# A change to a kernel

A Trainium2 kernel in raw Bass. Each change is traced through the code before it is run; then its result is given, and at the end why.

## The inputs

The reference program's inputs, by name, type and shape:

~~~text
L0_attn_x: float32 [2, 2048, 256]
L0_attn_Wq: float32 [256, 256]
L0_attn_bq: float32 [256]
L0_attn_Wk: float32 [256, 256]
L0_attn_bk: float32 [256]
L0_attn_Wv: float32 [256, 256]
L0_attn_bv: float32 [256]
L0_attn_Wo: float32 [256, 256]
L0_attn_bo: float32 [256]
L0_ffn_wqkv: float32 [2, 256, 1536]
L0_ffn_q_scale: float32 [2, 64]
L0_ffn_k_scale: float32 [2, 64]
L0_ffn_wo: float32 [2, 512, 256]
L0_ffn_ln_g: float32 [2, 256]
L0_ffn_ln_b: float32 [2, 256]
L0_ffn_w1: float32 [2, 256, 1364]
L0_ffn_b1: float32 [2, 1364]
L0_ffn_w2: float32 [2, 682, 256]
L0_ffn_b2: float32 [2, 256]
~~~

## The kernel

This version passes the check below. Parts that the changes do not touch are left out, as marked.

~~~python
from contextlib import ExitStack
import concourse.bass as bass
import numpy as np
from concourse import mybir
F32 = mybir.dt.float32
BF16 = mybir.dt.bfloat16
F32R = mybir.dt.float32r
ACT = mybir.ActivationFunctionType
ALU = mybir.AluOpType
AX = mybir.AxisListType
P = 128
B, T, C = 2, 2048, 256
NT = B * T // P
TB = T // P
H1, D1 = 16, 16
NH = B * H1
NC = C // P
# ... lines 18 to 25 left out
GROUP = 4
QKV_LEAD = 4
SPLIT_ROWS = 3 * D1
# ... lines 29 to 33 left out
HALF = 256
# ... lines 35 to 43 left out
CHUNK = 8
# ... lines 45 to 48 left out
class Stacks:
    def __init__(self, nc, ctx, qk_dram):
        sb = lambda n, s, d=F32: ctx.enter_context(nc.sbuf_tensor(n, s, d))
        sem = nc.alloc_semaphore
# ... lines 53 to 62 left out
class Division:
    def __init__(self, nc, ctx, stacks):
        sem = nc.alloc_semaphore
# ... lines 66 to 86 left out
def project_phase(nc, ins, x_sb, VO, qk_dram, ident, stacks, qkT_stored):
    with ExitStack() as ctx:
        sb = lambda n, s, d=F32: ctx.enter_context(nc.sbuf_tensor(n, s, d))
        ps = lambda n, s, d=F32: ctx.enter_context(nc.psum_tensor(n, s, d))
        sem = nc.alloc_semaphore
        HD = D1 // 2
# ... lines 93 to 99 left out
        cos_sb = sb("cos1_sb", [P, TB, HD])
        sin_sb = sb("sin1_sb", [P, TB, 2, HD])
# ... lines 102 to 127 left out
        LOW_ROW = 32
# ... lines 129 to 134 left out
        exists = lambda v: 0 <= v < NT
# ... lines 136 to 138 left out
        def _(sp):
# ... lines 140 to 142 left out
            for g in range(NT // GROUP):
                b, tokens = g * GROUP // TB, slice(g * GROUP % TB * P, (g * GROUP % TB + GROUP) * P)
                sp.wait_ge(qkT_split, GROUP * (g + 1))
                for part, tile in enumerate((hiT, loT)):
                    for c in range(4):
                        heads = slice(b * H1 + c % 2 * (H1 // 2), b * H1 + (c % 2 + 1) * (H1 // 2))
                        rows = qk_dram[c // 2, part, heads].rearrange("h d t -> (h d) t")
# ... lines 150 to 159 left out
        def _(dve):
            for t in steps:
# ... lines 162 to 170 left out
                if t == -1:
                    dve.wait_ge(w_rounded, 2)
                    nc.vector.tensor_tensor(w_lo[:], w_sb, w_hi[:], ALU.subtract)
                    rows = slice(LOW_ROW, LOW_ROW + 32)
# ... lines 175 to 205 left out
        def _(pool):
# ... lines 207 to 217 left out
            def negate(i):
                n, start, stop = Q_MINUS_PIECES[i]
                rows = slice(0, SPLIT_ROWS)
# ... lines 221 to 283 left out
        def _(act):
# ... lines 285 to 288 left out
            for t in steps:
# ... lines 290 to 297 left out
                if t == -2:
# ... lines 299 to 301 left out
                    nc.scalar.copy(bias_parts[:], bias_sb[:]).then_inc(w_rounded, 1)
                if exists(t):
# ... lines 304 to 307 left out
                    nc.scalar.copy(qk[:, s], psQK[:, s]).then_inc(qk_copied, 1)
                    nc.scalar.copy(V1[:, b * H1:(b + 1) * H1, t % TB, :], psV[:, s, 0:C].rearrange("p (h d) -> p h d", h=H1)).then_inc(v_copied, 1)
                if exists(t - 2):
# ... lines 311 to 315 left out
                    nc.scalar.copy(hiT[:, g % 2, :, at * P:(at + 1) * P], psR[:, v % 2].rearrange("p (c t) -> p c t", c=4)).then_inc(qkT_rounded, 1)
def make_mask(nc, pool, mask_sb):
# ... lines 318 to 320 left out
    for keys in (slice(0, P), slice(2 * P, 3 * P)):
# ... lines 322 to 325 left out
def attention_phase(nc, ins, division, VO, mask_sb, weights, ident, load_output_weights, stacks, qkT_stored):
    with ExitStack() as ctx:
        sb = lambda n, s, d=F32: ctx.enter_context(nc.sbuf_tensor(n, s, d))
# ... lines 329 to 339 stand in the diff
        m_rows = sb("m_rows", [2 * TB, P], F32R)
        o_stage = sb("o_stage", [P, 2, 512])
# ... lines 342 to 346 left out
        consts_made = sem("consts_made")
        for_max_loaded, for_scores_loaded, q_minus_made = stacks.for_max_loaded, stacks.for_scores_loaded, stacks.q_minus_made
        rows_loaded = [sem(f"rows_loaded{slot}") for slot in range(BODY)]
        head_begun, rows_copied = sem("head_begun"), sem("rows_copied")
        act_filled, act_emptied = sem("act_bank_filled"), sem("act_bank_emptied")
        dve_filled, dve_emptied = sem("dve_unit_filled"), sem("dve_unit_emptied")
        pv_done, pv_copied, v_made = (sem(n) for n in ("pv_done", "pv_copied", "v_made"))
        head_max_made, m_high_made, m_parts_made = sem("head_max_made"), sem("m_high_made"), sem("m_parts_made")
# ... lines 355 to 385 left out
        def _(sp):
# ... lines 387 to 391 left out
            def move_outputs(n):
                c, place = n // CHUNK, n % CHUNK * D1
                sp.wait_ge(pv_copied, n + 1)
                for j in range(BLOCKS):
                    columns = slice(j * 512, (j + 1) * 512)
                    sp.dma_start(division.sums_dram[0, n:n + 1, columns], o_stage[VW * j + D1:VW * j + D1 + 1, n % 2]).then_inc(division.stored, 16)
                    sp.dma_start(outputs[place:place + D1, c, columns], o_stage[VW * j:VW * j + D1, n % 2]).then_inc(outputs_moved, 16)
            def prepare_weights(i):
                if 0 < i <= len(PIECES):
                    sp.wait_ge(weights.parts_split, i)
                    if i - 1 >= IN_PLACE:
                        width = weights.raw_piece(ins, i - 1).shape[-1]
                        for part, piece in enumerate((piece_hi, piece_lo)):
                            sp.dma_start(weights.stored_piece(i - 1, part), piece[:, 0:width].bitcast(F32)).then_inc(weights.parts_stored, 16)
                if i < len(PIECES):
                    source = weights.raw_piece(ins, i)
                    sp.dma_start(raw_piece[:, 0:source.shape[-1]], source).then_inc(weights.raw_loaded, 16)
# ... lines 409 to 412 left out
            for n in range(NH):
# ... lines 414 to 425 left out
                    division.spread_inverse(sp, n - 2)
                if n >= 1:
# ... lines 428 to 435 stand in the diff
            move_outputs(NH - 1)
            division.spread_inverse(sp, NH - 2)
# ... lines 438 to 440 left out
        def _(pool):
# ... lines 442 to 446 left out
            def maxima_and_values(n):
# ... lines 448 to 450 left out
                nc.gpsimd.tensor_tensor(out=m_parts[:, TB:2 * TB], in0=head_max[:], in1=m_parts[:, 0:TB], op=ALU.subtract).then_inc(m_parts_made, 1)
                nc.gpsimd.tensor_copy(v_ones[:, n % BODY, :, 0:D1], values[:, n]).then_inc(v_made, 1)
                pool.wait_ge(v_made, n + 1)
            def divide(c, j):
                columns = slice(j * 512, (j + 1) * 512)
                pool.wait_ge(division.inverse_loaded, 16 * CHUNK * (c + 1))
                pool.wait_ge(outputs_moved, 16 * BLOCKS * CHUNK * (c + 1))
                nc.gpsimd.tensor_tensor(out=outputs[:, c, columns], in0=outputs[:, c, columns], in1=inverse[:, columns], op=ALU.mult).then_inc(division.divided, 1)
            def split_piece(i):
                width = weights.raw_piece(ins, i).shape[-1]
# ... lines 461 to 467 stand in the diff
                        pool.wait_ge(weights.parts_stored, 32 * (i - IN_PLACE))
                pool.wait_ge(weights.raw_loaded, 16 * (i + 1))
                nc.gpsimd.tensor_copy(hi, raw).then_inc(weights.part_high_made, 1)
                pool.wait_ge(weights.part_high_made, i + 1)
                nc.gpsimd.tensor_tensor(out=lo, in0=raw, in1=hi, op=ALU.subtract).then_inc(weights.parts_split, 1)
            for n in range(NH):
                maxima_and_values(n)
                if 0 <= n - 2 < len(PIECES):
# ... lines 476 to 482 left out
        def _(pe):
# ... lines 484 to 513 left out
            def weigh(step, half):
# ... lines 515 to 520 left out
                columns = slice(half * HALF, (half + 1) * HALF)
# ... lines 522 to 526 left out
            def first_difference(t, k):
# ... lines 528 to 531 left out
                out, rows = for_act(2 * t + k), slice(0, SPLIT_ROWS)
# ... lines 533 to 632 left out
LAYERS = 2
H2, D2 = 8, 64
INNER = H2 * D2
HID = 682
HW = HID // P
HR = P // 2
HC = HW + 1
assert HID % P <= HR
W1_CHUNKS = 2 * HW + 1
W1_COLUMNS = W1_CHUNKS * P
NO_KEY, NO_SCORE = 1e30, 3e38
PAIRS = ((0, 2), (1, 3), (4, 6), (5, 7))
PLACE = {h: (j, u) for j, pair in enumerate(PAIRS) for u, h in enumerate(pair)}
BANKS = 8
# ... lines 647 to 653 stand in the diff
        sb = lambda n, s, d=F32: ctx.enter_context(nc.sbuf_tensor(n, s, d))
        sem = nc.alloc_semaphore
# ... lines 656 to 664 stand in the diff
        self.ln_b = sb("ln_b_sb", [P, LAYERS, NC])
        self.b1 = sb("b1_sb", [P, LAYERS, W1_CHUNKS])
# ... lines 667 to 691 stand in the diff
        eng.wait_ge(self.b2_copied, 16)
        eng.dma_start(self.b2, self.b2_dram.partition_broadcast(P)).then_inc(self.small_loaded, 16)
        for name, tile in (("ln_g", self.ln_g), ("ln_b", self.ln_b), ("b1", self.b1), ("b1", self.b1_dve)):
            eng.dma_start(tile[:], ins[name]).then_inc(self.small_loaded, 16)
    SMALL = 6 * 16
    def load_wo(self, eng, ins, l):
        eng.dma_start(self.wo[:], ins["wo2"][l].rearrange("(k p) n -> p k n", p=P)).then_inc(self.wo_loaded, 16)
# ... lines 699 to 714 stand in the diff
        sem = nc.alloc_semaphore
        def buffers_in(space):
            used = [0]
            def take(*shape):
                n = int(np.prod(shape))
                view = space[:, used[0]:used[0] + n]
                used[0] += n
                assert used[0] <= space.shape[1]
                names = "abcd"[:len(shape)]
# ... lines 724 to 732 stand in the diff
        qk, squares = by_a(outputs[:, 4, first_half]), by_a(outputs[:, 4, second_half])
        qk_rot = squares
# ... lines 735 to 738 left out
        tables_small = sb("tables_small3", [P, NC + 1, C])
# ... lines 740 to 746 left out
        qks_swapped = sb("qks_swapped", [P, LAYERS, 2, D2])
        xT_hi, xT_lo = in_k(4, NC, P + 1), in_k(4, NC, P + 1)
# ... lines 749 to 752 left out
        wo1_sb, bo1_sb = spare[:, 0:NC], spare[:, NC]
        hn = spare[:, NC]
        y = spare[:, 0:NC].rearrange("p k (v t) -> p k v t", v=2)
# ... lines 756 to 762 stand in the diff
        in_q = buffers_in(stacks.q[:].rearrange("p b t -> p (b t)")[:, 2 * NC * W1_COLUMNS:])
        x1_in = [space(2, C).bitcast(F32) for space in (in_q, in_k)]
        zeros = stacks.q_minus[0:1, OPENING - 1].bitcast(F32)
        bank = [ctx.enter_context(nc.psum_tensor(f"bank{b}", [P, 512], F32)) for b in range(BANKS)]
        S_BANK, QKV_BANK, PT_BANK, H_BANK = (4, 5, 6, 7), (4, 5, 6), (7, 3, 4, 5), (0, 1, 2, 7, 3, 4)
        O_BANK = (7, 3, 1, 0)
        HT_BANK, OT_BANK, Y_BANK, XT_BANK, F_BANK = 6, 5, 1, 2, (0, 3)
        qkT_bank = lambda v: (6, 0) if v else (6, 5)
        xT_done, qkv_done, S_done, hT_done, PT_done, H_done, oT_done, qkT_done, Y_done, F_done = (
            sem(f"{n}_done") for n in ("xT", "qkv", "S", "hT", "PT", "H", "oT", "qkT", "Y", "F"))
        exps_made, qk_copied, squares_made, v_copied, PT_by_act, y_made, gate_made, oT_copied, qT_copied, kT_copied, xT_rounded, out_normed = (
            sem(n) for n in ("exps3_made", "qk3_copied", "squares_made", "v3_copied", "PT_by_act", "y3_made", "gate_made", "oT_copied", "qT_copied",
                             "kT_copied", "xT3_rounded", "out_normed"))
        max_made, xT_split, rsums_made, normed_dve, cos_done, norm2_made, PT_by_dve, rot_made, rotary_done, x_mid_made = (
            sem(n) for n in ("max3_made", "xT3_split", "rsums3_made", "normed_by_dve", "cos3_done", "norm2_made", "PT_by_dve", "rot3_made", "rotary_done", "x_mid_made"))
        hstats_made, mv_made, hn_made, act_made, x_new, fstats_made, fmv_made, fnmr_made, scales_made, qscale_made = (
            sem(n) for n in ("hstats_made", "hmv_made", "hn_made", "act_made", "x_new", "fstats_made", "fmv_made", "fnmr_made", "scales_made", "qscale_made"))
        normed_pool, var_made, rstd_made, x_b2_made, sin_made, norm2_floor, rnorm_made, y_high_made, y_split, tables_made, fvar_made, frstd_made, out_made = (
            sem(n) for n in ("normed_by_pool", "var3_made", "hrstd_made", "x_b2_made", "sin3_made", "norm2_floor_made", "rnorm_made", "y_high_made", "y3_split",
                             "rotary_tables_made", "fvar_made", "frstd_made", "out_made"))
        columns_made = sem("constant_columns_made")
# ... lines 784 to 789 stand in the diff
        outputs_exist = lambda k: 0 <= k < PAIRS1
        joined = lambda k: slice(0 if outputs_exist(k) else 2, 4 if outputs_exist(k - 3) else 2)
        batch_of, first_of = lambda k: k // QUARTER % 2, lambda k: k // (2 * QUARTER) * 2 * QUARTER + k % QUARTER * 2
        x_of = lambda k: x_sb[:, batch_of(k) * TB + first_of(k):batch_of(k) * TB + first_of(k) + 2]
        def normed_with(v):
            t = position(v)
            return 2 * (t // (2 * QUARTER) * 2 * QUARTER + v % 2 * QUARTER + t % (2 * QUARTER) // 2) + t % 2 + 1
        steps = range(-1, TILES + 4)
        exists = lambda v: 0 <= v < TILES
        layer = lambda v: v // NT
        first = lambda v: v % NT < 2
        position = lambda v: v % NT // 2
        place = lambda v: v % 2 * TB + position(v)
        current = lambda v: v % 4 // 2
# ... lines 804 to 811 left out
        def _(sp):
# ... lines 813 to 821 left out
            def shift(v):
                s = v % 4
                sp.wait_ge(x_mid_made, v + 1)
# ... lines 825 to 831 stand in the diff
            for k in range(PAIRS1):
                b, t = batch_of(k), first_of(k)
# ... lines 834 to 841 stand in the diff
                    for f in range(2):
                        load_x1(f)
# ... lines 844 to 852 left out
            sp.wait_ge(out_stored, 16 * (NT // 2))
        @block.gpsimd
        def _(pool):
# ... lines 856 to 872 stand in the diff
                p4 = probs[j][:, :, block_slice(v).start * P:block_slice(v).stop * P]
                nc.gpsimd.tensor_tensor(out=p4, in0=p4, in1=rsums[:, j].unsqueeze(2).to_broadcast([P, 2, P * len(key_blocks(v))]), op=ALU.mult).then_inc(normed_pool, 1)
# ... lines 875 to 877 left out
            def add_b2(v):
                pool.wait_ge(x_mid_made, v + 1)
                nc.gpsimd.tensor_tensor(out=x_sb[:, place(v)], in0=x_mid[:, v % 4, 0:2].rearrange("p a c -> p (a c)"), in1=b2_sb[:, layer(v)], op=ALU.add).then_inc(x_b2_made, 1)
            def sines(v):
                pool.wait_ge(tables_made, 2 * (v // 2 + 1))
# ... lines 883 to 887 left out
                for lo, hi in ((0, D2 // 2), (D2 // 2, 0)):
                    last = nc.gpsimd.tensor_tensor(out=o4[:, :, :, lo:lo + D2 // 2], in0=q4[:, :, :, hi:hi + D2 // 2],
                                                   in1=sin_table[:, v // 2 % 2, :, lo:lo + D2 // 2].unsqueeze(2).to_broadcast([P, 2, H2, D2 // 2]), op=ALU.mult)
# ... lines 891 to 896 left out
            def split_y(v):
                p, here = v // 2, slice(v % 2 * P, (v % 2 + 1) * P)
                pool.wait_ge(y_made, v + 1)
                if p >= 2:
                    pool.wait_ge(H_done, HC * (p - 1))
# ... lines 902 to 907 stand in the diff
                pool.wait_ge(fvar_made, f + 1)
                nc.gpsimd.tensor_tensor(out=frstd, in0=fvar_eps, in1=minus_half[:, 0:2], op=ALU.pow).then_inc(frstd_made, 1)
# ... lines 910 to 913 left out
            def divide_last(j):
                c, columns = NH // CHUNK - 1, slice(j * 512, (j + 1) * 512)
                pool.wait_ge(division.inverse_loaded, 16 * NH)
                nc.gpsimd.tensor_tensor(out=outputs[:, c, columns], in0=outputs[:, c, columns], in1=division.inverse[:, columns], op=ALU.mult).then_inc(division.divided, 1)
# ... lines 918 to 937 left out
            for t in steps:
# ... lines 939 to 952 left out
                    outputs_step(PAIRS1 + 2)
                if exists(t + 2):
# ... lines 955 to 960 stand in the diff
                if p is not None:
                    last_deviation(p - NT // 2)
            add_x1(NT // 2 - 1)
        @block.tensor
        def _(pe):
            pe.wait_ge(weights.parts_split, IN_PLACE)
            def transposed_x(v):
                if layer(v):
# ... lines 969 to 971 left out
                if v >= 4 and v % 2 == 1:
                    pe.wait_ge(act_made, HC * ((v - 5) // 2) + 3)
                elif v:
                    pe.wait_ge(xT_split, v)
                for k in range(NC):
                    last = nc.tensor.transpose(bank[XT_BANK][:, k * P:(k + 1) * P], x_sb[:, place(v), k * P:(k + 1) * P], ident[:])
                last.then_inc(xT_done, 1)
            def project(v):
# ... lines 980 to 986 stand in the diff
                    columns = slice(a * INNER, (a + 1) * INNER)
                    for k in range(NC):
                        tokens = slice(1 - k, 1 - k + P)
                        for n, (x_part, w_part) in enumerate(((xT_hi, hi), (xT_hi, lo), (xT_lo, hi))):
                            last = nc.tensor.matmul(bank[QKV_BANK[a]][:], x_part[:, v % 4, k, tokens], w_part[:, k, columns],
                                                    start=(k == 0 and n == 0), stop=(k == NC - 1 and n == 2))
                    last.then_inc(qkv_done, 1)
            def scores(v):
# ... lines 995 to 999 left out
                for both in ((0, 1), (2, 3)):
                    if both == (0, 1):
                        if hidden_before:
                            pe.wait_ge(act_made, HC * ((v - 4) // 2) + 6)
# ... lines 1004 to 1007 left out
                    else:
                        if hidden_before:
                            pe.wait_ge(act_made, HC * ((v - 4) // 2) + 4)
# ... lines 1011 to 1014 left out
                    for u in range(2):
                        for j in both:
                            h = PAIRS[j][u]
                            rows = slice(h % 2 * D2, (h % 2 + 1) * D2)
# ... lines 1019 to 1096 left out
            def transposed_q_k(v):
                t = v - 2
                pe.wait_ge(rotary_done, v + 1)
                for a in range(2):
# ... lines 1101 to 1105 left out
                    if a == 1 and t >= 2:
                        if t % 2 == 0:
                            pe.wait_ge(act_made, HC * ((t - 2) // 2) + 1)
# ... lines 1109 to 1115 left out
            def attended(v):
                t = v - 1
                if v % NT == 0:
                    pe.wait_ge(weights.wo_loaded, 16 * (layer(v) + 1))
# ... lines 1120 to 1122 left out
                if t >= 2 and t % 2 == 0:
                    pe.wait_ge(act_made, HC * ((t - 2) // 2) + 2)
                elif v:
                    pe.wait_ge(x_mid_made, v)
                for c in range(4):
                    last = nc.tensor.matmul(bank[Y_BANK][:, 0:C], oT[:, c], wo_sb[:, c], start=(c == 0), stop=(c == 3))
                last.then_inc(Y_done, 1)
# ... lines 1130 to 1145 stand in the diff
                if k == QUARTER:
                    pe.wait_ge(division.divided, BLOCKS * (NH // CHUNK - 1) + BLOCKS // 2)
# ... lines 1148 to 1152 left out
                for i in range(2):
                    tokens = slice((first_of(k) + i) * P, (first_of(k) + i + 1) * P)
                    nc.tensor.matmul(out[:, i], ident[:], bo1_sb, start=True, stop=False)
                    for c in range(NC):
# ... lines 1157 to 1193 left out
                if t >= 0 and exists(t + 3):
                    transposed_x(t + 3)
# ... lines 1196 to 1202 stand in the diff
                    act.wait_ge(max_made, 4 * v + j + 1)
                    for u in range(2):
# ... lines 1205 to 1207 left out
            def copy_projected(v):
                for a in range(2):
# ... lines 1210 to 1213 left out
                    nc.scalar.copy(qk[:, a], bank[QKV_BANK[a]][:]).then_inc(qk_copied, 1)
                    nc.scalar.activation(squares[:, a], bank[QKV_BANK[a]][:], ACT.Square).then_inc(squares_made, 1)
                act.wait_ge(qkv_done, 3 * v + 3)
                nc.scalar.copy(v_sb[:, v % 4], bank[QKV_BANK[2]][:]).then_inc(v_copied, 1)
            def copy_PT(v):
                for j in (0, 2):
                    act.wait_ge(PT_done, 4 * v + j + 1)
                    src = bank[PT_BANK[j]].rearrange("p (u b q) -> p u b q", u=2, b=2)
                    nc.scalar.copy(PT[:, j, :, block_slice(v)], src[:, :, block_slice(v)]).then_inc(PT_by_act, 1)
            def affine(v):
# ... lines 1224 to 1226 left out
                for k in range(NC):
                    last = nc.scalar.activation(y[:, k, v % 2], bank[HT_BANK][:, k * P:(k + 1) * P], ACT.Identity,
                                                bias=lnb_sb[:, layer(v), k:k + 1], scale=lng_sb[:, layer(v), k:k + 1])
                last.then_inc(y_made, 1)
            def gelu(p):
                l = layer(2 * p)
# ... lines 1233 to 1244 stand in the diff
            def copy_qT_kT(v):
                act.wait_ge(qkT_done, 2 * v + 1)
                nc.scalar.copy(qT[:].rearrange("p c t -> p (c t)"), bank[qkT_bank(v)[0]][:]).then_inc(qT_copied, 1)
                act.wait_ge(qkT_done, 2 * v + 2)
                nc.scalar.copy(kT[:, v % 2, current(v)].rearrange("p c t -> p (c t)"), bank[qkT_bank(v)[1]][:]).then_inc(kT_copied, 1)
            def round_xT(v):
                act.wait_ge(xT_done, v + 1)
                nc.scalar.copy(xT_hi[:, v % 4, :, 1:], bank[XT_BANK][:, 0:C].rearrange("p (k t) -> p k t", k=NC))
                after = xT_hi[:, (v + 2) % 4, 1, 0:1]
                nc.scalar.copy(after, zero_col if first(v + 2) else bank[XT_BANK][:, C - 1:C]).then_inc(xT_rounded, 1)
# ... lines 1255 to 1259 left out
            def normalise_outputs(dst, src, k, column, made):
                nc.scalar.activation(dst, src, ACT.Identity, bias=onmr[:, k % 4, column:column + 1], scale=orstd[:, k % 4, column:column + 1]).then_inc(made, 1)
# ... lines 1262 to 1285 left out
            for t in steps:
                if t == NT - 1:
                    act.wait_ge(Y_done, NT)
# ... lines 1289 to 1295 stand in the diff
                    outputs_step(PAIRS1 + 1)
                if exists(t + 2):
                    copy_projected(t + 2)
                    if t == -1:
# ... lines 1300 to 1306 stand in the diff
                    affine(t)
                if t % 2 == 0 and exists(t - 2):
                    gelu((t - 2) // 2)
                    if t == NT:
                        weights.load_w1(act, 1)
                if exists(t + 1):
# ... lines 1313 to 1320 stand in the diff
        @block.vector
        def _(dve):
            dve.wait_ge(weights.small_loaded, weights.SMALL)
            for l in range(LAYERS):
                nc.vector.tensor_scalar(qks_sb[:, l, 0], qks_sb[:, l, 0], -8.0, None, ALU.mult).then_inc(qscale_made, 1)
            dve.wait_ge(qscale_made, LAYERS)
            nc.vector.tensor_scalar(qks_swapped[:, :, :, 0:D2 // 2], qks_sb[:, :, :, D2 // 2:], -1.0, None, ALU.mult).then_inc(scales_made, 1)
            nc.vector.tensor_copy(qks_swapped[:, :, :, D2 // 2:], qks_sb[:, :, :, 0:D2 // 2]).then_inc(scales_made, 1)
            dve.wait_ge(columns_made, 2)
# ... lines 1330 to 1371 left out
            def normalise_mid(v):
# ... lines 1373 to 1375 left out
                nc.vector.tensor_scalar(hn[:].rearrange("p (a c) -> p a c", a=2), x_mid[:, v % 4, 0:3:2], mv[:, 0:1], rstd, ALU.subtract, ALU.mult).then_inc(hn_made, 1)
            def cosines(v, a):
                if a == 0:
                    dve.wait_ge(tables_made, 2 * (v // 2 + 1))
                dve.wait_ge(squares_made, 2 * v + a + 1)
                nc.vector.tensor_tensor(qk_cos[:, a].rearrange("p (h d) -> p h d", d=D2), bank[QKV_BANK[a]][:].rearrange("p (h d) -> p h d", d=D2),
                                        cos_table[:, v // 2 % 2, a].unsqueeze(1).to_broadcast([P, H2, D2]), ALU.mult).then_inc(cos_done, 1)
            def square_norms(v):
# ... lines 1384 to 1386 left out
                nc.vector.tensor_reduce(norm2, squares.rearrange("p a (h d) -> p (a h) d", d=D2), AX.X, ALU.add).then_inc(norm2_made, 1)
# ... lines 1388 to 1397 left out
            def scale_keys(v):
                dve.wait_ge(rot_made, v + 1)
                dve.wait_ge(rnorm_made, v + 1)
                nc.vector.tensor_tensor(qk_rot[:, 1].rearrange("p (h d) -> p h d", d=D2), qk_cos[:, 1].rearrange("p (h d) -> p h d", d=D2),
                                        rnorm[:, v % 2, H2:].unsqueeze(2).to_broadcast([P, H2, D2]), ALU.mult).then_inc(rotary_done, 1)
# ... lines 1403 to 1409 stand in the diff
                nc.vector.tensor_tensor(x_mid[:, v % 4, 0:2].rearrange("p a c -> p (a c)"), bank[Y_BANK][:, 0:C], x_sb[:, place(v)], ALU.add).then_inc(x_mid_made, 1)
            def last_statistics(p):
# ... lines 1412 to 1423 left out
            def divide_last(j):
                c, columns = NH // CHUNK - 1, slice(j * 512, (j + 1) * 512)
                dve.wait_ge(division.inverse_loaded, 16 * NH)
                nc.vector.tensor_tensor(outputs[:, c, columns], outputs[:, c, columns], division.inverse[:, columns], ALU.mult).then_inc(division.divided_dve, 1)
# ... lines 1428 to 1524 left out
def program(nc, ins, out):
    with ExitStack() as ctx:
# ... lines 1527 to 1531 left out
        qk_dram = nc.dram_tensor("qk_dram", (2, 2, NH, D1, T), F32).ap()
# ... lines 1533 to 1548 left out
def kernel(**inputs):
# ... lines 1550 to 1565 left out
    def chunked(w, axis):
        a, gate = np.split(w, 2, axis=axis)
        (a, a_rest), (gate, gate_rest) = (np.split(x, [HW * P], axis=axis) for x in (a, gate))
        pad = [(0, 0)] * w.ndim
        pad[axis] = (0, HR - HID % P)
        return np.concatenate([a, gate, np.pad(a_rest, pad), np.pad(gate_rest, pad)], axis=axis)
    def by_partition(w):
        return w.reshape(LAYERS, -1, P).transpose(2, 0, 1)
    arrays = {
        "x": i["attn_x"],
        "wqkv1": np.concatenate([i["attn_Wq"].T, i["attn_Wk"].T, i["attn_Wv"].T], axis=1),
        "bqkv1": np.concatenate([i["attn_bq"], i["attn_bk"], i["attn_bv"]]),
        "cos1": np.cos(fr).astype(f32),
        "sin1": np.concatenate([-np.sin(fr), np.sin(fr)], axis=1).astype(f32),
        "wo1": i["attn_Wo"].T,
        "bo1": i["attn_bo"],
# ... lines 1582 to 1588 stand in the diff
        "ln_b": by_partition(i["ffn_ln_b"]),
        "b1": by_partition(chunked(i["ffn_b1"], 1)),
        "cos2": np.concatenate([qc, kc], axis=1).astype(f32),
        "sin2": np.concatenate([qs, ks], axis=1).astype(f32),
    }
    arrays = {k: np.ascontiguousarray(v) for k, v in arrays.items()}
    nc = bacc.Bacc("TRN2", target_bir_lowering=False, num_devices=1)
    ins = {k: nc.dram_tensor("in_" + k, v.shape, mybir.dt.from_np(v.dtype), kind="ExternalInput").ap()
           for k, v in arrays.items()}
    out = nc.dram_tensor("out_0", (B, T, C), F32, kind="ExternalOutput").ap()
    program(nc, ins, out)
    r = run_bass_kernel_spmd(nc, [{"in_" + k: v for k, v in arrays.items()}], core_ids=[0])
    return r.results[0]["out_0"]
~~~

## The check

Each version is built for the chip and then run in the instruction-level simulator with its race detector on. The run must end, and the outputs must be finite and agree with the reference within bounds. A version can fail by a data race, a semaphore race, a deadlock, NaN or inf, wrong values, a read of memory that it has not written, or a refusal by the build. The simulator fills memory that was never written with NaN and refuses most reads of bytes that still belong to an earlier tile.

## Change 1, to the kernel above

~~~diff
--- before.py
+++ after.py
@@ -329,11 +329,11 @@
         ps = lambda n, s, d=F32: ctx.enter_context(nc.psum_tensor(n, s, d))
         sem = nc.alloc_semaphore
         q_stack, k_stack, q_minus_first = stacks.q, stacks.k, stacks.q_minus
+        pieces = sb("weight_pieces", [P, 3, PIECE])
         v_ones = sb("v_ones", [P, BODY, TB, VW])
         probs = sb("probs", [P, PROBS, 512])
         excess = probs[:, PROBS - BLOCKS:].rearrange("p (i k) c -> p i k c", i=2)
-        spare_pieces = weights.tables[:].rearrange("p a t h d -> p (a t h d)").rearrange("p (i c) -> p i c", c=PIECE)
-        raw_piece, piece_hi, piece_lo = spare_pieces[:, 0], spare_pieces[:, 1].bitcast(F32R), spare_pieces[:, 2].bitcast(F32R)
+        raw_piece, piece_hi, piece_lo = pieces[:, 0], pieces[:, 1].bitcast(F32R), pieces[:, 2].bitcast(F32R)
         mx = sb("mx", [P, BODY, TB, 2])
         head_max = sb("head_max", [P, TB])
         m_parts = sb("m_parts", [P, P])
@@ -428,8 +428,8 @@
                     division.load_sums(sp, n - 1)
                     prepare_weights(n - 1)
                 if n == TABLES_HEAD:
-                    sp.wait_ge(weights.parts_stored, 32 * (len(PIECES) - IN_PLACE))
-                    weights.load_tables(sp, ins)
+                    for p in range(2):
+                        weights.load_tables(sp, ins, p)
                 if n == TABLES_HEAD + 1:
                     weights.load_small(sp, ins)
             division.store_inverse(sp, NH - 2)
@@ -461,7 +461,7 @@
                 raw = raw_piece[:, 0:width]
                 if i < IN_PLACE:
                     _, _, k, columns = PIECES[i]
-                    hi, lo = weights.wqkv_hi[0][:, k, columns], weights.wqkv_lo[:, k, columns]
+                    hi, lo = weights.wqkv_hi[:, k, columns], weights.wqkv_lo[:, k, columns]
                 else:
                     hi, lo = piece_hi[:, 0:width], piece_lo[:, 0:width]
                     if i > IN_PLACE:
@@ -647,7 +647,8 @@
 TILES = LAYERS * NT
 PIECE = 512
 PIECES = ([("wqkv2", l, k, slice(a, a + PIECE)) for l in range(LAYERS) for k in range(NC) for a in range(0, 3 * INNER, PIECE)]
-          + [("w1", l, k, slice(a, min(a + PIECE, W1_COLUMNS))) for l in range(LAYERS) for k in range(NC) for a in range(0, W1_COLUMNS, PIECE)])
+          + [("w1", l, k, slice(a, min(a + PIECE, W1_COLUMNS))) for l in range(LAYERS) for k in range(NC) for a in range(0, W1_COLUMNS, PIECE)]
+          + [("w2", l, None, slice(a, a + PIECE)) for l in range(LAYERS) for a in range(0, HC * C, PIECE)])
 IN_PLACE = NC * 3 * INNER // PIECE
 class Weights:
     def __init__(self, nc, ctx, stacks):
@@ -656,9 +657,10 @@
         self.nc = nc
         self.wqkv_parts = nc.dram_tensor("wqkv2_parts", (2, P, NC, 3 * INNER), F32).ap()
         self.w1_parts = nc.dram_tensor("w1_parts", (LAYERS, 2, P, NC, W1_COLUMNS), F32).ap()
-        self.wqkv_hi = [sb("wqkv2_hi0", [P, NC, 3 * INNER], F32R)]
+        self.w2_parts = nc.dram_tensor("w2_parts", (LAYERS, 2, P, HC * C), F32).ap()
+        self.wqkv_hi = sb("wqkv2_hi", [P, NC, 3 * INNER], F32R)
         self.wqkv_lo = sb("wqkv2_lo", [P, NC, 3 * INNER], F32R)
-        self.tables = sb("tables2", [P, 2, TB, 2, D2 // 2])
+        self.tables = sb("tables2", [P, 2, 2, 2, D2 // 2])
         self.qk_scale = sb("qk_scale_sb", [P, LAYERS, 2, D2])
         self.b2 = stacks.q_minus[:, TB:TB + LAYERS * C // P].rearrange("p t c -> p (t c)").rearrange("p (l c) -> p l c", l=LAYERS).bitcast(F32)
         self.ln_g = sb("ln_g_sb", [P, LAYERS, NC])
@@ -667,25 +669,25 @@
         self.b1_dve = sb("b1_dve", [P, LAYERS, W1_CHUNKS])
         self.raw_loaded, self.part_high_made, self.parts_split, self.parts_stored = (sem(n) for n in ("raw_loaded", "part_high_made", "parts_split", "parts_stored"))
         self.b2_dram, self.b2_copied = nc.dram_tensor("b2_copy", (LAYERS, C), F32).ap(), sem("b2_copied")
-        self.tables_loaded, self.small_loaded = sem("tables2_loaded"), sem("small2_loaded")
+        self.tables_loaded, self.small_loaded = [sem(f"tables2_loaded{i}") for i in range(2)], sem("small2_loaded")
         self.wqkv1_loaded, self.w1_loaded, self.wo_loaded, self.w2_loaded = (sem(n) for n in ("wqkv2_1_loaded", "w1_2_loaded", "wo2_loaded", "w2_loaded"))
     def place_wide(self, ctx, stacks):
         sb = lambda n, s, d=F32: ctx.enter_context(self.nc.sbuf_tensor(n, s, d))
         in_q = stacks.q[:].rearrange("p b t -> p (b t)")
         self.w1 = tuple(in_q[:, part * NC * W1_COLUMNS:(part + 1) * NC * W1_COLUMNS].rearrange("p (k n) -> p k n", k=NC) for part in range(2))
         self.wo = sb("wo2_sb", [P, INNER // P, C])
-        self.w2 = sb("w2_sb", [P, HC, C])
-    def place_second(self, in_k):
-        self.wqkv_hi.append(in_k(NC, 3 * INNER))
+        self.w2 = tuple(sb(f"w2_{part}", [P, HC, C], F32R) for part in ("hi", "lo"))
     def raw_piece(self, ins, i):
         name, l, k, columns = PIECES[i]
-        return ins[name][l].rearrange("(k p) n -> p k n", p=P)[:, k, columns]
+        return ins[name][l][:, columns] if name == "w2" else ins[name][l].rearrange("(k p) n -> p k n", p=P)[:, k, columns]
     def stored_piece(self, i, part):
         name, l, k, columns = PIECES[i]
+        if name == "w2":
+            return self.w2_parts[l, part, :, columns]
         return self.wqkv_parts[part, :, k, columns] if name == "wqkv2" else self.w1_parts[l, part, :, k, columns]
-    def load_tables(self, eng, ins):
+    def load_tables(self, eng, ins, p):
         for i, name in enumerate(("cos2", "sin2")):
-            eng.dma_start(self.tables[:, i], ins[name].rearrange("(t p) (a d) -> p t a d", p=P, a=2)).then_inc(self.tables_loaded, 16)
+            eng.dma_start(self.tables[:, p % 2, i], ins[name].rearrange("(t p) (a d) -> p t a d", p=P, a=2)[:, p % TB]).then_inc(self.tables_loaded[p % 2], 16)
     def load_small(self, eng, ins):
         eng.dma_start(self.qk_scale[:], ins["qk_scale"].partition_broadcast(P)).then_inc(self.small_loaded, 16)
         eng.dma_start(self.b2_dram, ins["b2"]).then_inc(self.b2_copied, 16)
@@ -699,16 +701,17 @@
     def load_w1(self, eng, l):
         for part in range(2):
             eng.dma_start(self.w1[part].bitcast(F32), self.w1_parts[l, part]).then_inc(self.w1_loaded, 16)
-    def load_w2(self, eng, ins, l):
-        eng.dma_start(self.w2[:], ins["w2"][l].rearrange("(k p) n -> p k n", p=P)).then_inc(self.w2_loaded, 16)
+    def load_w2(self, eng, l):
+        for part in range(2):
+            eng.dma_start(self.w2[part][:].rearrange("p k n -> p (k n)").bitcast(F32), self.w2_parts[l, part]).then_inc(self.w2_loaded, 16)
     def load_first(self, eng, ins):
         self.load_wo(eng, ins, 0)
         eng.wait_ge(self.parts_stored, 32 * (len(PIECES) - IN_PLACE))
         self.load_w1(eng, 0)
-        self.load_w2(eng, ins, 0)
-    def load_second_wqkv(self, eng, part):
-        place = (self.wqkv_hi[1], self.wqkv_lo)[part]
-        eng.dma_start(place[:].bitcast(F32), self.wqkv_parts[part]).then_inc(self.wqkv1_loaded, 16)
+        self.load_w2(eng, 0)
+    def load_second_wqkv(self, eng):
+        for part, place in enumerate((self.wqkv_hi, self.wqkv_lo)):
+            eng.dma_start(place[:].bitcast(F32), self.wqkv_parts[part]).then_inc(self.wqkv1_loaded, 16)
 def feed_forward_phase(nc, ins, weights, stacks, division, x_sb, outputs, spare, wo1_loaded, x1_dram, mask_sb, ident, out):
     with ExitStack() as ctx:
         sb = lambda n, s, d=F32: ctx.enter_context(nc.sbuf_tensor(n, s, d))
@@ -724,9 +727,8 @@
                 return view.rearrange(f"p ({' '.join(names)}) -> p {' '.join(names)}", **dict(zip(names, shape)))
             return take
         in_k = buffers_in(stacks.k[:].rearrange("p b t -> p (b t)"))
-        weights.place_second(in_k)
-        wqkv_hi, wqkv_lo, (w1_hi, w1_lo), wo_sb, w2_sb = weights.wqkv_hi, weights.wqkv_lo, weights.w1, weights.wo, weights.w2
-        qks_sb, cos_sb, sin_sb, b2_sb = weights.qk_scale, weights.tables[:, 0], weights.tables[:, 1], weights.b2
+        wqkv_hi, wqkv_lo, (w1_hi, w1_lo), wo_sb, (w2_hi, w2_lo) = weights.wqkv_hi, weights.wqkv_lo, weights.w1, weights.wo, weights.w2
+        qks_sb, cos_sb, sin_sb, b2_sb = weights.qk_scale, weights.tables[:, :, 0], weights.tables[:, :, 1], weights.b2
         lng_sb, lnb_sb, b1_sb, b1_dve = weights.ln_g, weights.ln_b, weights.b1, weights.b1_dve
         first_half, second_half = slice(0, T // 2), slice(T // 2, T)
         by_a = lambda space: space.rearrange("p (a c) -> p a c", a=2)
@@ -756,7 +758,7 @@
         in_minus = buffers_in(stacks.q_minus[:].rearrange("p t c -> p (t c)"))
         hT_hi, hT_lo = in_minus(2, NC, 2 * P), in_minus(2, NC, 2 * P)
         gate = sb("gate3", [P, HC, 2 * P])
-        act_T = gate
+        act_hi, act_lo = in_k(HC, 2 * P), in_k(HC, 2 * P)
         y_normed = gate[:, 0:4].rearrange("p (s i) c -> p s i c", s=2)
         norms = buffers_in(sb("norms1", [P, 176])[:])
         ostats, omv, ovar_eps, orstd, onmr = norms(4, 4, 6), norms(4, 4, 2), norms(4, 4), norms(4, 4), norms(4, 4)
@@ -784,6 +786,7 @@
         o_done, o_normed, x1_made, x1_normed = sem("o_done"), sem("o_normed"), sem("x1_made"), sem("x1_normed")
         ostats_made, omv_made, ovar_made, orstd_made, onmr_made = (sem(f"{x}_o_made") for x in ("stats", "mv", "var", "rstd", "nmr"))
         x1_stored = [sem(f"x1_stored{i}") for i in range(3)]
+        act_high_made, act_split = sem("act_high_made"), sem("act_split")
         shifted, x1_loaded, out_stored = [sem(f"shifted{i}") for i in range(2)], [sem(f"x1_loaded{i}") for i in range(2)], sem("out_stored")
         PAIRS1 = NT // 2
         QUARTER = TB // 4
@@ -825,7 +828,7 @@
                 sp.dma_start(x_mid[1:P, s, 2], x_mid[0:P - 1, s, 1]).then_inc(shifted[v % 2], 16)
                 above = zeros if first(v) else x_mid[P - 1:P, (v - 2) % 4, 1]
                 if v < 2:
-                    sp.wait_ge(columns_made, 3)
+                    sp.wait_ge(columns_made, 4)
                 sp.dma_start(x_mid[0:1, s, 2], above).then_inc(shifted[v % 2], 16)
             division.store_inverse(sp, NH - 1)
             division.spread_inverse(sp, NH - 1)
@@ -834,8 +837,11 @@
                 sp.wait_ge(x1_made, k + 1)
                 sp.dma_start(x1_pairs[:, b, t:t + 2], x_of(k)).then_inc(x1_stored[k % 3], 16)
             weights.load_first(sp, ins)
-            weights.load_second_wqkv(sp, 0)
             for t in steps:
+                if t % 2 == 1 and exists(t + 5):
+                    p = (t + 5) // 2
+                    sp.wait_ge(tables_made, 2 * (p - 1))
+                    weights.load_tables(sp, ins, p)
                 if t == 1:
                     for i in range(3):
                         sp.wait_ge(x1_stored[i], 16 * len(range(i, PAIRS1, 3)))
@@ -856,17 +862,19 @@
             nc.gpsimd.memset(minus_half, -0.5).then_inc(columns_made, 1)
             nc.gpsimd.memset(zero_col, 0.0).then_inc(columns_made, 1)
             pool.wait_ge(columns_made, 2)
+            nc.gpsimd.memset(gate[HR:P, HW], 0.0).then_inc(columns_made, 1)
+            pool.wait_ge(columns_made, 3)
             nc.gpsimd.memset(zeros, 0.0).then_inc(columns_made, 1)
-            pool.wait_ge(columns_made, 3)
-            pool.wait_ge(weights.tables_loaded, 32)
+            pool.wait_ge(columns_made, 4)
             pool.wait_ge(weights.small_loaded, weights.SMALL)
             pool.wait_ge(scales_made, 2)
             def rotary_tables(p):
+                pool.wait_ge(weights.tables_loaded[p % 2], 32 * (p // 2 + 1))
                 if p >= 2:
                     pool.wait_ge(cos_done, 4 * (p - 1))
                 by_half = lambda a: a.rearrange("p a (s d) -> p a s d", s=2)
                 for table, source, scales in ((cos_table, cos_sb, qks_sb), (sin_table, sin_sb, qks_swapped)):
-                    nc.gpsimd.tensor_tensor(out=by_half(table[:, p % 2]), in0=source[:, position(2 * p)].unsqueeze(2).to_broadcast([P, 2, 2, D2 // 2]),
+                    nc.gpsimd.tensor_tensor(out=by_half(table[:, p % 2]), in0=source[:, p % 2].unsqueeze(2).to_broadcast([P, 2, 2, D2 // 2]),
                                             in1=by_half(scales[:, layer(2 * p)]), op=ALU.mult).then_inc(tables_made, 1)
             def normalise(v, j):
                 pool.wait_ge(rsums_made, 4 * v + j + 1)
@@ -902,6 +910,11 @@
                 nc.gpsimd.tensor_copy(hT_hi[:, p % 2, :, here], y[:, :, v % 2]).then_inc(y_high_made, 1)
                 pool.wait_ge(y_high_made, v + 1)
                 nc.gpsimd.tensor_tensor(out=hT_lo[:, p % 2, :, here], in0=y[:, :, v % 2], in1=hT_hi[:, p % 2, :, here], op=ALU.subtract).then_inc(y_split, 1)
+            def split_hidden(p):
+                for i in range(2):
+                    chunks = slice(i * HC // 2, (i + 1) * HC // 2)
+                    pool.wait_ge(act_high_made, 2 * p + i + 1)
+                    nc.gpsimd.tensor_tensor(out=act_lo[:, chunks], in0=gate[:, chunks], in1=act_hi[:, chunks], op=ALU.subtract).then_inc(act_split, 1)
             def last_deviation(f):
                 pool.wait_ge(fmv_made, f + 1)
                 nc.gpsimd.tensor_scalar(fvar_eps, fmv[:, :, 1], EPS, None, ALU.add).then_inc(fvar_made, 1)
@@ -955,6 +968,8 @@
                     inverse_norms(t + 2)
                 if exists(t):
                     split_y(t)
+                if t % 2 == 0 and exists(t - 2):
+                    split_hidden((t - 2) // 2)
                 if exists(t + 3) and (t + 3) % 2 == 0:
                     rotary_tables((t + 3) // 2)
                 p = finished_pair(t)
@@ -980,7 +995,7 @@
                 pe.wait_ge(xT_split, v + 1)
                 if v == NT:
                     pe.wait_ge(weights.wqkv1_loaded, 32)
-                hi, lo = wqkv_hi[layer(v)], wqkv_lo
+                hi, lo = wqkv_hi, wqkv_lo
                 for a in range(3):
                     if v:
                         pe.wait_ge(max_made, 4 * (v - 1) + a + 1)
@@ -1130,16 +1145,19 @@
             def hidden_out(v):
                 t = v + 3 - v % 2
                 if v % NT == 0:
-                    pe.wait_ge(weights.w2_loaded, 16 * (layer(v) + 1))
-                pe.wait_ge(act_made, HC * (v // 2 + 1))
+                    pe.wait_ge(weights.w2_loaded, 32 * (layer(v) + 1))
                 if v % 2 == 0:
                     if exists(t + 1):
                         pe.wait_ge(kT_copied, t + 2)
                 elif exists(t + 1):
                     pe.wait_ge(PT_by_dve, 2 * (t + 1) + 1)
-                for c in range(HC):
-                    rows = slice(0, P if c < HW else HR)
-                    last = nc.tensor.matmul(bank[F_BANK[v % 2]][:, 0:C], act_T[rows, c, v % 2 * P:(v % 2 + 1) * P], w2_sb[rows, c], start=(c == 0), stop=(c == HC - 1))
+                out, tokens = bank[F_BANK[v % 2]][:, 0:C], slice(v % 2 * P, (v % 2 + 1) * P)
+                for i, (a_part, w_part) in enumerate(((act_hi, w2_hi), (act_hi, w2_lo), (act_lo, w2_hi))):
+                    for c in range(HC):
+                        if c % (HC // 2) == 0 and i != 1:
+                            pe.wait_ge(act_high_made if i == 0 else act_split, 2 * (v // 2) + c // (HC // 2) + 1)
+                        rows = slice(0, P if c < HW else HR)
+                        last = nc.tensor.matmul(out, a_part[rows, c, tokens], w_part[rows, c], start=(i == 0 and c == 0), stop=(i == 2 and c == HC - 1))
                 last.then_inc(F_done, 1)
             def outputs_of_first(k):
                 b, out = batch_of(k), bank[O_BANK[k % 4]][:].rearrange("p (i c) -> p i c", i=2)
@@ -1196,7 +1214,7 @@
         @block.scalar
         def _(act):
             act.wait_ge(weights.small_loaded, weights.SMALL)
-            act.wait_ge(columns_made, 2)
+            act.wait_ge(columns_made, 3)
             def exponentials(v):
                 keys = slice(block_slice(v).start * P, block_slice(v).stop * P)
                 for j in range(4):
@@ -1233,12 +1251,18 @@
                 for j in range(HC):
                     act.wait_ge(H_done, HC * p + j + 1)
                     if j == 0 and p:
-                        act.wait_ge(F_done, 2 * p)
+                        act.wait_ge(act_split, 2 * p)
                     if j < HW:
                         last = nc.scalar.activation(gate[:, j], bank[H_BANK[j]][:, 2 * P:], ACT.Gelu, bias=b1_sb[:, l, HW + j:HW + j + 1])
                     else:
                         last = nc.scalar.activation(gate[0:HR, j], bank[H_BANK[j]][HR:P, 0:2 * P], ACT.Gelu, bias=b1_sb[HR:P, l, 2 * HW:])
                     last.then_inc(gate_made, 1)
+            def round_hidden(p, i):
+                chunks = slice(i * HC // 2, (i + 1) * HC // 2)
+                act.wait_ge(act_made, HC * p + chunks.stop)
+                if i == 0 and p:
+                    act.wait_ge(F_done, 2 * p)
+                nc.scalar.copy(act_hi[:, chunks], gate[:, chunks]).then_inc(act_high_made, 1)
             def copy_oT(v):
                 act.wait_ge(oT_done, v + 1)
                 nc.scalar.copy(oT[:].rearrange("p c t -> p (c t)"), bank[OT_BANK][:]).then_inc(oT_copied, 1)
@@ -1289,7 +1313,7 @@
                     weights.load_wo(act, ins, 1)
                 if t == NT + 2:
                     act.wait_ge(F_done, NT)
-                    weights.load_w2(act, ins, 1)
+                    weights.load_w2(act, 1)
                 if exists(t + 1):
                     exponentials(t + 1)
                 if t == -1:
@@ -1300,7 +1324,7 @@
                         for k in range(PAIRS1 + 2, PAIRS1 + 5):
                             outputs_step(k)
                     if t + 2 == NT - 1:
-                        weights.load_second_wqkv(act, 1)
+                        weights.load_second_wqkv(act)
                 if exists(t + 1):
                     copy_PT(t + 1)
                 if exists(t):
@@ -1313,8 +1337,12 @@
                     copy_oT(t + 1)
                 if exists(t + 2):
                     copy_qT_kT(t + 2)
+                if t % 2 == 0 and exists(t - 2):
+                    round_hidden((t - 2) // 2, 0)
                 if t >= 0 and exists(t + 3):
                     round_xT(t + 3)
+                if t % 2 == 0 and exists(t - 2):
+                    round_hidden((t - 2) // 2, 1)
                 p = finished_pair(t)
                 if p is not None:
                     normalise_last(p - NT // 2)
@@ -1403,7 +1431,7 @@
             def gated(p, j):
                 dve.wait_ge(gate_made, HC * p + j + 1)
                 rows, column = (slice(0, P), j) if j < HW else (slice(0, HR), 2 * HW)
-                nc.vector.scalar_tensor_tensor(act_T[rows, j], bank[H_BANK[j]][rows, 0:2 * P], b1_dve[rows, layer(2 * p), column:column + 1],
+                nc.vector.scalar_tensor_tensor(gate[rows, j], bank[H_BANK[j]][rows, 0:2 * P], b1_dve[rows, layer(2 * p), column:column + 1],
                                                gate[rows, j], ALU.add, ALU.mult).then_inc(act_made, 1)
             def add_attended(v):
                 dve.wait_ge(Y_done, v + 1)
@@ -1582,7 +1610,7 @@
         "wqkv2": i["ffn_wqkv"],
         "wo2": i["ffn_wo"],
         "w1": chunked(i["ffn_w1"], 2),
-        "w2": np.pad(i["ffn_w2"], ((0, 0), (0, HC * P - HID), (0, 0))),
+        "w2": np.pad(i["ffn_w2"], ((0, 0), (0, HC * P - HID), (0, 0))).reshape(LAYERS, HC, P, C).transpose(0, 2, 1, 3).reshape(LAYERS, P, HC * C),
         "qk_scale": np.stack([i["ffn_q_scale"], i["ffn_k_scale"]], axis=1),
         "b2": i["ffn_b2"],
         "ln_g": by_partition(i["ffn_ln_g"]),
~~~

### Trace

1. Hunks in order:
   - Attention allocations: the split pieces move from `weights.tables` to a new `weight_pieces` [P, 3, 512].
   - SP: the `parts_stored` wait at `TABLES_HEAD` goes, and table slots 0 and 1 are loaded.
   - `split_piece`: `wqkv_hi` is no longer a list.
   - `PIECES` gains w2. `Weights` gets `w2_parts`, one `wqkv_hi`, two-slot tables and two semaphores for them.
   - `w2` becomes a hi/lo pair, with new loaders.
   - FF views: `place_second` leaves `in_k`; `act_hi`, `act_lo` enter it.
   - New semaphores `act_high_made`, `act_split`; `columns_made` now counts to 4.
   - SP streams tables; Pool zeroes a gate corner, waits per table slot and gains `split_hidden`.
   - PE: `project` and `hidden_out`. ACT: `gelu` wait, `round_hidden`, w2 and second-wqkv loads.
   - DVE: `act_T` is renamed `gate`. Host: w2 layout.

2. Piece counts. wqkv2 gives 2·2·3 = 12. W1_COLUMNS = 11·128 = 1408, three pieces each, giving 12. w2 has HC·C = 1536 columns, giving 2·3 = 6. The total is 30 and IN_PLACE is 6. Is there room in 32 heads? SP calls `prepare_weights(n - 1)` for i = 0..30; i = 30 waits `parts_split` 30 and stores piece 29. Pool splits n-2 = 0..29. At n = 31 Pool splits piece 29 while SP waits for it, the same one-head lag as at every earlier trip. The count closes exactly. `raw_piece` for w2 is [P, 512], with `k` None never indexed.

3. Reuse of the pieces. Piece 7 waits `parts_stored` 32·1, and piece 29 waits 32·23, so only one pair of stores is in flight and the sum is unambiguous. A raw load is issued only after `parts_split, i`, so `raw_piece` is free.

4. Does the removed wait at `TABLES_HEAD` expose anything? It protected tables from overlapping the pieces; they are now separate tensors, so the table loads need no wait. Readers of the DRAM parts: `load_first` still has `eng.wait_ge(self.parts_stored, 32 * (len(PIECES) - IN_PLACE))`, 768, before w1 and w2. The second-wqkv load is on ACT at t = 29. By then ACT depends on PE work that waited for the w2 load SP issued after that wait, so it is ordered.

5. The pieces now live only in the attention phase. Can piece 29's stores still read `piece_hi` when a later tensor takes its bytes? `load_wo` is issued before the 768 wait, and no printed line at the end of attention waits for it. Lines 438 to 440, the address given to `wo` and what closes the block are left out. SP does continue with `move_outputs(NH - 1)` and, next phase, all `x1_made` waits before `load_wo`, but none of those is a wait on `parts_stored`. This remains a possible hazard, not shown by the code.

6. Space. In attention, +6 KiB pieces and -7 KiB tables (8 to 1). In FF, w2 is +6 KiB and tables -7. In `in_k`, 2·1536 = 3072 elements leave, and 6·256·2 = 3072 enter. The totals do not grow.

7. Tables. `load_tables` p = 0, 1 come from attention. At t = -1 SP loads p = 2 after `tables_made` 2, which is table 0 finished, so slot 0 is free. At t = 57, p = 31 waits 60. Pool makes p = (t+3)//2, so SP runs one pair ahead. Waits are 32·(p//2+1) per slot, and the next load of a slot follows the `tables_made` of the previous use, so no increments mix. Index p % 16 equals `position(2 * p)`. `source[:, p % 2]` is [P,2,32], broadcast to [P,2,2,32] as intended. At t = -1, can SP hang? It needs only `rotary_tables(0)`, whose call is in left-out code; the printed loop makes p = 1 at t = -1, so p = 0 must precede it.

8. `columns_made`. The two first memsets reach 2, then the gate corner makes 3 after a wait, and `zeros` makes 4 after another. ACT waits 3, SP 4, DVE 2. Each threshold has one meaning.

9. Unwritten bytes. `round_hidden` copies all 128 rows of chunks 3..5, but `gelu` writes only rows 0:64 of chunk 5. `gate[HR:P, HW]` is memset to 0 and ACT waits for it. `y_normed` covers chunks 0..3, so nothing spoils it. The 64-row start is an ordinary partition start.

10. Hidden split, p = 0. DVE increments `act_made` 1..6; `round_hidden(0, 0)` waits 3, `(0, 1)` waits 6. `act_high_made` is 1, 2; Pool subtracts at 1, 2; PE waits 1 and 2 of each for i = 0 and i = 2. For i = 1, act_hi was already waited and w2_lo is covered by `w2_loaded` 32. For p = 15 the values are 31 and 32, for p = 31 they are 63 and 64. All agree.

11. Overwrites. `gelu(p)` waits `act_split` 2p before writing gate: Pool's reads are done, and each followed ACT's copy through `act_high_made`. `act_hi` is rewritten after `F_done` 2p, and Pool's read of it was covered by that same gelu wait. `act_lo` is rewritten after `act_high_made`, itself after `F_done` 2p. The removed `F_done` wait in `gelu` is thus replaced.

12. Cycle? ACT at t = 2p+2 waits `F_done` 2p, and `hidden_out` for p-1 carries t = 2p+1, one step earlier. The first half needs gated 0..2, and `transposed_x(t+3)` already waits count 3. The second half comes after `round_xT(t+3)`; `scores(t+2)` asks for count 6. Pool's `split_hidden` comes before `rotary_tables(t+3)`, which feeds the later pair. The orders of DVE and PE are partly left out, but the printed waits form no cycle.

13. wqkv and w2 reloads. ACT issues both wqkv loads after `copy_projected(31)`, which waited `qkv_done` 96, so all layer-0 reads have ended; `project(32)` waits 32. w2 of layer 1 follows `F_done` 32, and PE waits 64.

14. Operands. Both sides of each new matmul are 4-byte F32R. Pool touches SBUF only. The accumulation starts at i = 0, c = 0 and stops at i = 2, c = 5 in one bank; the Trainium skill's PSUM page asks for exactly one first flag per group. No other group opens between these matmuls. The host transpose gives [P, (k c)], matching `w2[part]` [P, HC, C]. hi·hi + hi·lo + lo·hi keeps the needed precision.

15. Weighing. No certain fault was found. The riskiest new access inside the printed code is the rewrite of gate and `act_hi`, closed by `act.wait_ge(act_split, 2 * p)` and `act.wait_ge(F_done, 2 * p)`. The remaining doubt is step 5, a data race at the phase boundary if nothing unseen orders the last stores. The forecast is a pass.

Verdict before the run: it passes the check (chance of passing: 69 in 100).

### Result

The version passed the check. It also gave the right result on a Trainium2 chip.

## Why change 1 passed

A near version failed with a data race:

~~~text
RaceCondition: Serialization hazard (Pool instruction with Q7 core 4 writing SBUF partitions 64-79 then Pool instruction with Q7 core 0 writing SBUF partitions 64-79): the earlier instruction is Pool instruction #325 and engine Pool is only synchronized with Pool instructions through #323 when the current instruction issues; two Q7 cores both reading, or both writing, the same 16 SBUF partitions at the same time can corrupt data and hang the Pool engine (seen on trn2 hardware). Make the Pool engine wait for the earlier instruction's completion before it issues the current one.
Earlier instruction:
[cut]
~~~

From that version to this one:

~~~diff
--- before.py
+++ after.py
@@ -862,4 +862,5 @@
             nc.gpsimd.memset(minus_half, -0.5).then_inc(columns_made, 1)
             nc.gpsimd.memset(zero_col, 0.0).then_inc(columns_made, 1)
+            pool.wait_ge(columns_made, 2)
             nc.gpsimd.memset(gate[HR:P, HW], 0.0).then_inc(columns_made, 1)
             pool.wait_ge(columns_made, 3)
~~~

The riskiest added instruction is Pool's `nc.gpsimd.memset(gate[HR:P, HW], 0.0)`. It writes partitions 64 to 127, so its Q7 cores are counted from partition 64: core 0 writes 64-79. The memset just before it, `nc.gpsimd.memset(zero_col, 0.0)`, covers all 128 partitions, since `round_xT` copies `zero_col` into every row of `xT_hi`, and there core 4 writes 64-79.

Two different cores would then write the same 16 partitions with nothing between them. The Trainium skill's GPSIMD page says that consecutive Pool instructions are no barrier between the cores; that two cores writing the same partitions is a hazard even at different addresses comes from the message.

The passing version has `pool.wait_ge(columns_made, 2)` between the two. The count reaches 2 only when both earlier memsets have completed. `pool.wait_ge(columns_made, 3)` parts no such pair: the memset of `zeros` writes only partition 0, which the gate memset does not touch.

The near version lacks just that first wait. Its message names core 4, then core 0, on partitions 64-79, with Pool synchronized only through #323 while the earlier write is #325. This fits the memset pair, though the message does not name the instructions. Before the change there was no memset starting at partition 64 among these, and the wait for 2 stood before `zeros`.

The trace in hindsight. Step 8 decided it: each Pool memset from the gate corner on follows a wait for the earlier ones. It argued from count thresholds, and neither it nor step 9 counted Q7 cores from start partition 64, so the line that matters was passed over lightly; step 9's "The 64-row start is an ordinary partition start" ends just where the core shift begins. Step 15 named "the rewrite of gate and `act_hi`" as the riskiest access and did not weigh the Pool memsets, where the near run fails. Step 5's doubt about the last stores brought no report in the passing run. Steps 7 and 12 rested partly on left-out code.

To carry over. When a Pool instruction starting at a partition other than 0 is added beside others, count the Q7 cores from its start partition and check that a completion wait or an explicit drain separates it from any Pool instruction in which a different core touches the same 16 partitions in the same way (both reading, or both writing).
